# A change to a kernel

A Trainium2 kernel in Tile for eight cores. Each change is traced through the code before it is run; then its result is given, and at the end why.

## The inputs

From the reference program:

~~~python
kernel_name = 'mk_hybrid_d1_jaxref_r8_65cbdb'
~~~

The reference program's inputs, by name, type and shape, before any split over the cores:

~~~text
L0_attn_a_x: bfloat16 [2, 1024, 128]
L0_attn_a_W_qk: bfloat16 [128, 2048]
L0_attn_a_W_out: bfloat16 [1024, 128]
L0_attn_b_W_in: bfloat16 [128, 512]
L0_attn_b_b_in: bfloat16 [512]
L0_attn_b_conv_w: bfloat16 [256, 3]
L0_attn_b_conv_b: bfloat16 [256]
L0_attn_b_W_dt: bfloat16 [256, 64]
L0_attn_b_b_dt: bfloat16 [64]
L0_attn_b_W_B: bfloat16 [256, 64]
L0_attn_b_b_B: bfloat16 [64]
L0_attn_b_W_C: bfloat16 [256, 64]
L0_attn_b_b_C: bfloat16 [64]
L0_attn_b_W_si: bfloat16 [64, 256]
L0_attn_b_b_si: bfloat16 [256]
L0_attn_b_D: bfloat16 [256]
L0_attn_b_W_out: bfloat16 [256, 128]
L0_attn_b_b_out: bfloat16 [128]
L0_ffn_gate_w: bfloat16 [128, 16]
L0_ffn_gate_b: bfloat16 [16]
L0_ffn_shared_wg: bfloat16 [128, 64]
L0_ffn_shared_wu: bfloat16 [128, 64]
L0_ffn_shared_wd: bfloat16 [64, 128]
L0_ffn_experts_wg: bfloat16 [16, 128, 64]
L0_ffn_experts_wu: bfloat16 [16, 128, 64]
L0_ffn_experts_wd: bfloat16 [16, 64, 128]
~~~

## The kernel

This version passes the check below.

~~~python
import contextlib
import concourse.bass as bass
from concourse import mybir
from concourse.expressions import smax
BF = mybir.dt.bfloat16
F32 = mybir.dt.float32
ACT = mybir.ActivationFunctionType
OP = mybir.AluOpType
PSUM = bass.MemoryType.PSUM
ENG = mybir.EngineType
ORDERED = {ENG.PE, ENG.Activation, ENG.DVE, ENG.Pool}
def input_shard_spec():
    return {"L0_attn_a_x": ("core_a", None, None)}
def rsqrt(nc, out, var, half):
    nc.vector.tensor_scalar(out=out, in0=var, scalar1=1e-5, scalar2=None, op0=OP.add)
    nc.gpsimd.tensor_tensor(out=out, in0=out, in1=half, op=OP.pow)
def layer_norm(nc, pool, x, out, half):
    st = pool.tile([128, 2, 6], F32, name="lnst")
    mv = pool.tile([128, 2, 2], F32, name="lnmv")
    rs = pool.tile([128, 2], F32, name="lnrs")
    for t in range(2):
        nc.vector.bn_stats(out=st[:, t, :], in_=x[:, t, :])
        nc.vector.bn_aggr(out=mv[:, t, :], in_=st[:, t, :])
        rsqrt(nc, rs[:, t:t + 1], mv[:, t, 1:2], half[:, 0:1])
    for t in range(2):
        nc.vector.tensor_scalar(out=out[:, t, :], in0=x[:, t, :], scalar1=mv[:, t, 0:1], scalar2=rs[:, t:t + 1], op0=OP.subtract, op1=OP.mult)
def warm_pe(nc, warm, bank, n):
    for k in range(n):
        nc.tensor.matmul(bank, lhsT=warm[:, 0:128], rhs=warm[:], start=True, stop=True)
def kernel(tc, ins, outs):
    nc = tc.nc
    x = ins["L0_attn_a_x"]
    out = outs[0]
    W = {k.replace("L0_attn_a_", "a_").replace("L0_attn_b_", "b_").replace("L0_ffn_", "f_"): (v[:, :, :] if len(v.shape) == 3 else v[:, :] if len(v.shape) == 2 else v[:]) for k, v in ins.items()}
    es = contextlib.ExitStack()
    with es:
        cp = es.enter_context(tc.tile_pool(name="const", bufs=1))
        wk = es.enter_context(tc.tile_pool(name="work", bufs=2))
        js = nc.sync.partition_id() % 4
        xk = cp.tile([128, 8, 128], BF, name="xk")
        xs = x[0].rearrange("(kb p) c -> p kb c", p=128)
        nc.sync.dma_start(out=xk[:, 0:4, :], in_=xs[:, 0:4, :])
        nc.scalar.dma_start(out=xk[:, 4:8, :], in_=xs[:, 4:8, :])
        wqk = cp.tile([128, 2048], BF, name="wqk")
        nc.scalar.dma_start(out=wqk[:, 1024:2048], in_=W["a_W_qk"][:, 1024:2048])
        nc.sync.dma_start(out=wqk[:, 0:1024], in_=W["a_W_qk"][:, 0:1024])
        xo = cp.tile([128, 2, 128], BF, name="xo")
        xv = x[0].rearrange("(i m) c -> i m c", m=128)[:, bass.ds(js * 32, 32), :].rearrange("i (r t) c -> i r (t c)", t=2)
        nc.sync.dma_start(out=xo[:].rearrange("p t c -> p (t c)"), in_=xv)
        def load(name, shape, src):
            t = cp.tile(shape, BF, name=name)
            nc.sync.dma_start(out=t[:], in_=src)
            return t
        wo = load("wo", [128, 8, 128], W["a_W_out"].rearrange("(g r) o -> r g o", r=128))
        win = load("win", [128, 512], W["b_W_in"])
        cwb = cp.tile([128, 256, 3], BF, name="cwb")
        nc.sync.dma_start(out=cwb[:], in_=W["b_conv_w"].rearrange("i k -> (i k)").partition_broadcast(128).rearrange("p (i k) -> p i k", k=3))
        binr = load("binr", [1, 256], W["b_b_in"][0:256].rearrange("(o i) -> o i", o=1))
        convb, bing, binm, Dc, bsi = (load(n, [128, 2], s.rearrange("(h p) -> p h", p=128)) for n, s in (
            ("convb", W["b_conv_b"]), ("bing", W["b_b_in"][256:512]), ("binm", W["b_b_in"][0:256]), ("Dc", W["b_D"]), ("bsi", W["b_b_si"])))
        cw = load("cw", [128, 2, 3], W["b_conv_w"].rearrange("(h p) k -> p h k", p=128))
        bdt = load("bdt", [64, 1], W["b_b_dt"].rearrange("(p o) -> p o", o=1))
        bBr, bCr = (load(n, [1, 64], W["b_b_" + n[1]].rearrange("(o i) -> o i", o=1)) for n in ("bBr", "bCr"))
        wdt, wB, wC = (load("w" + n, [128, 2, 64], W["b_W_" + n].rearrange("(h p) s -> p h s", p=128)) for n in ("dt", "B", "C"))
        wsi = load("wsi", [64, 256], W["b_W_si"])
        wob = load("wob", [128, 2, 128], W["b_W_out"].rearrange("(h p) o -> p h o", p=128))
        bob = load("bob", [128, 128], W["b_b_out"].partition_broadcast(128))
        gw = load("gw", [128, 16], W["f_gate_w"])
        gbias = load("gbias", [128, 16], W["f_gate_b"].partition_broadcast(128))
        swg = load("swg", [128, 64], W["f_shared_wg"])
        swu = load("swu", [128, 64], W["f_shared_wu"])
        swd = load("swd", [64, 128], W["f_shared_wd"])
        ewg = load("ewg", [128, 16, 64], W["f_experts_wg"].rearrange("e d i -> d e i"))
        ewu = load("ewu", [128, 16, 64], W["f_experts_wu"].rearrange("e d i -> d e i"))
        ewd = load("ewd", [128, 8, 128], W["f_experts_wd"].rearrange("(p e) i o -> (e i) p o", e=2))
        hal = cp.tile([128, 8, 16], BF, name="hal")
        allc = cp.tile([64, 8, 16], F32, name="allc")
        every = cp.tile([128, 8, 256], BF, name="every")
        with tc.manual_schedule(engines=ORDERED):
            pid = nc.vector.partition_id()
            jv = pid % 4
            bv = pid // 4
            warm = cp.tile([128, 512], BF, name="warm")
            nc.vector.memset(warm[:], 0.0)
            ident = cp.tile([128, 128], BF, name="ident")
            nc.gpsimd.memset(ident[:], 0.0)
            nc.gpsimd.affine_select(out=ident[:], in_=ident[:], compare_op=OP.not_equal, fill=1.0, base=0, pattern=[[-1, 128]], channel_multiplier=1)
            half = cp.tile([128, 4], F32, name="half")
            nc.gpsimd.memset(half[:], -0.5)
            xn = cp.tile([128, 8, 128], BF, name="xn")
            nc.gpsimd.memset(xn[:, :, 0:1], 1.0)
            cmat = cp.tile([128, 128], BF, name="cmat")
            nc.vector.tensor_copy(out=cmat[:], in_=ident[:])
            nc.vector.memset(cmat[0:1, :], -1.0)
            nc.vector.memset(cmat[0:1, 0:1], 0.0)
            mfull = cp.tile([128, 128], BF, name="mfull")
            nc.gpsimd.memset(mfull[:], 1.0)
            nc.gpsimd.affine_select(out=mfull[:], in_=mfull[:], compare_op=OP.is_ge, fill=0.0, base=0, pattern=[[1, 128]], channel_multiplier=-1)
            mask = cp.tile([128, 2, 2, 16], BF, name="mask")
            def make_mask():
                for k in range(2):
                    nc.vector.tensor_copy(out=mask[:, k, :, :], in_=mfull[:, bass.ds(jv * 32, 32)].rearrange("p (r t) -> p t r", t=2))
            def early_constants():
                nc.gpsimd.memset(sel[:], 0.0)
                sv = sel[:].rearrange("k p (f i) -> k (p f) i", f=2)
                nc.gpsimd.affine_select(out=sv, in_=sv, compare_op=OP.not_equal, fill=1.0, base=0, pattern=[[-1, 16], [0, 64]], channel_multiplier=1)
                nc.gpsimd.tensor_copy(out=identf[:], in_=ident[:])
                prep_steps[0]()
            identf = cp.tile([128, 128], F32, name="identf")
            gwf = cp.tile([128, 16], F32, name="gwf")
            sel = cp.tile([16, 8, 128], BF, name="sel")
            prep = dict(win=win, cwb=cwb, binr=binr, convb=convb, bing=bing, binm=binm, Dc=Dc, bsi=bsi, cw=cw, bdt=bdt, bBr=bBr, bCr=bCr,
                        wdt=wdt, wB=wB, wC=wC, wsi=wsi, wob=wob, bob=bob, ident=ident, half=half, warm=warm)
            x1 = cp.tile([128, 2, 128], F32, name="x1")
            prep_steps = ssm_prep(tc, cp, prep, jv, bv, gw, gwf)
            side = {14 + k: [f] for k, f in enumerate(prep_steps[1:])}
            attention(tc, cp, wk, xk, xn, wqk, wo, ident, cmat, mask, warm, xo, x1, jv, half, make_mask, early_constants, side, identf)
            ffnw = (gwf, gbias, swg, swu, swd, ewg, ewu, ewd, ident, identf, sel, half, warm)
            x2 = cp.tile([128, 2, 128], F32, name="x2")
            x3 = cp.tile([128, 2, 128], F32, name="x3")
            x4 = cp.tile([128, 2, 128], BF, name="x4")
            with tc.collective(replica_groups=[list(range(8))], shared_outs=[hal[:], allc[:], every[:]], sems=3) as cc:
                def gather(k, dst, src):
                    inc = cc.remote_dma_broadcast_einops(dst[:], src, remote_sem=cc.sems[k], repeat="R p f -> S p R f")
                    cc.wait_inc(cc.sems[k], inc, acquire=[dst[:]])
                ffn(tc, wk, x1, x2, ffnw, "f1")
                ssm(tc, wk, x2, x3, prep, lambda s: gather(0, hal, s), lambda s: gather(1, allc, s), hal, allc)
                ffn(tc, wk, x3, x4, ffnw, "f2")
                gather(2, every, x4[:].rearrange("p t c -> p (t c)"))
            ov = out.rearrange("b (i j r t) c -> b j i r (t c)", i=8, j=4, r=16)
            for r in range(8):
                (nc.gpsimd, nc.sync, nc.gpsimd, nc.scalar)[r % 4].dma_start(out=ov[r // 4][r % 4], in_=every[:, r, :])
def attention(tc, cp, wk, xk, xn, wqk, wo, ident, cmat, mask, warm, xo, x1, jv, half, make_mask, early_constants, side, identf):
    nc = tc.nc
    xnT = cp.tile([128, 1024], BF, name="xnT")
    wqT = cp.tile([128, 8, 128], BF, name="wqT")
    wkT = cp.tile([128, 8, 128], BF, name="wkT")
    A = cp.tile([128, 16, 128], BF, name="A")
    Bx = cp.tile([128, 16, 130], BF, name="Bx")
    qA = cp.tile([128, 8, 8, 2, 32], BF, name="qA")
    xq = cp.tile([128, 8, 2, 16], BF, name="xq")
    with tc.tile_pool(name="sp", bufs=4, space=PSUM) as sp, \
            tc.tile_pool(name="up", bufs=2, space=PSUM) as up, \
            tc.tile_pool(name="ptp", bufs=6) as ptp, \
            tc.tile_pool(name="usp", bufs=3) as usp, \
            tc.tile_pool(name="rcp", bufs=4) as rcp:
        def bank(dt=F32):
            return sp.tile([128, 512] if dt == F32 else [128, 1024], dt, name="S")
        copies = {"a": nc.scalar.copy, "v": nc.vector.tensor_copy}
        def wt(dst, off, half, eng):
            wp = bank()
            for k in range(4):
                c = off + (4 * half + k) * 128
                nc.tensor.matmul(wp[:, 128 * k:128 * k + 128], lhsT=wqk[:, c:c + 128], rhs=cmat[:], start=True, stop=True)
            copies[eng](out=dst[:, 4 * half:4 * half + 4, :], in_=wp[:].rearrange("p (a b) -> p a b", b=128))
        def prod(dst, lhs, rhs, g, eng):
            wp = bank()
            for k in range(4):
                h = 8 * (g // 2) + 2 * k + g % 2
                r = slice(64 * (h % 2), 64 * (h % 2) + 64)
                nc.tensor.matmul(wp[:, 128 * k:128 * k + 128], lhsT=lhs[r, h // 2, :], rhs=rhs[r, h // 2, :], start=True, stop=True)
            copies[eng](out=dst[:, 8 * (g // 2) + g % 2:8 * (g // 2) + 8:2, 0:128], in_=wp[:].rearrange("p (a b) -> p a b", b=128))
        def queries(p, eng):
            qp = bank()
            for k in range(2):
                nc.tensor.matmul(qp[:, 256 * k:256 * k + 256], lhsT=A[:, 2 * p + k, :], rhs=xq[:].rearrange("p i t r -> p (i t r)"), start=True, stop=True)
            copies[eng](out=qA[:, p, :, :, :].rearrange("p i h q -> p h i q"), in_=qp[:].rearrange("p (h i q) -> p h i q", h=2, i=8))
        def first_queries():
            for k, eng in ((0, "v"), (1, "a")):
                qp = bank()
                nc.tensor.matmul(qp[:, 0:256], lhsT=A[:, k, :], rhs=xq[:].rearrange("p i t r -> p (i t r)"), start=True, stop=True)
                copies[eng](out=qA[:, 0, :, k, :], in_=qp[:, 0:256].rearrange("p (i q) -> p i q", i=8))
        wps = up.tile([128, 512], F32, name="U")
        def dummies(n):
            for k in range(n):
                nc.tensor.matmul(wps[:], lhsT=warm[:, 0:128], rhs=warm[:], start=True, stop=True)
        dummies(9)
        st = wk.tile([128, 8, 6], F32, name="kst")
        mv = wk.tile([128, 8, 2], F32, name="kmv")
        rs = wk.tile([128, 8], F32, name="krs")
        for hf in range(2):
            g = slice(4 * hf, 4 * hf + 4)
            for k in range(4 * hf, 4 * hf + 4):
                nc.vector.bn_stats(out=st[:, k, :], in_=xk[:, k, :])
            for k in range(4 * hf, 4 * hf + 4):
                nc.vector.bn_aggr(out=mv[:, k, :], in_=st[:, k, :])
            rsqrt(nc, rs[:, g], mv[:, g, 1], half[:])
        def normalize(hf):
            for k in range(4 * hf, 4 * hf + 4):
                nc.vector.tensor_scalar(out=xn[:, k, 1:128], in0=xk[:, k, 1:128], scalar1=mv[:, k, 0:1], scalar2=rs[:, k:k + 1], op0=OP.subtract, op1=OP.mult)
        def trans(hf):
            tp = bank(BF)
            for k in range(4):
                nc.tensor.transpose(out=tp[:, 128 * k:128 * k + 128], in_=xn[:, 4 * hf + k, :], identity=ident[:])
            copies["av"[hf]](out=xnT[:, 512 * hf:512 * hf + 512], in_=tp[:, 0:512])
        wt(wkT, 1024, 0, "a")
        make_mask()
        wt(wqT, 0, 0, "a")
        normalize(0)
        early_constants()
        dummies(2)
        trans(0)
        normalize(1)
        prod(A, wqT, wkT, 0, "a")
        dummies(2)
        trans(1)
        prod(A, wqT, wkT, 1, "a")
        xqs = xnT[:].rearrange("p (i m) -> p i m", m=128)[:, :, bass.ds(jv * 32, 32)].rearrange("p i (r t) -> p i t r", t=2)
        nc.vector.tensor_copy(out=xq[:], in_=xqs)
        dummies(1)
        first_queries()
        nc.gpsimd.memset(Bx[:, :, 128:130], 0.0)
        nc.gpsimd.memset(Bx[0:1, :, 128:129], 1.0)
        blocks = [(p, kbs) for p in range(8) for kbs in ((0,), (7, 1), (6, 2), (5, 3), (4,))]
        S, P, U, UZ = {}, {}, {}, {}
        def score(b, ceil=None):
            p, kbs = blocks[b]
            S[b] = bank()
            o = 0
            for kb in kbs:
                n = 512 - 64 * kb
                nc.tensor.matmul(S[b][:, o:o + n], lhsT=xnT[:, 128 * kb:128 * kb + 128], rhs=qA[:, p, kb:8, :, :].rearrange("p i h q -> p (i h q)"), start=True, stop=True)
                o += n
            P[b] = ptp.tile([128, 512], BF, name="P")
            nc.scalar.activation(out=P[b][:, 0:o], in_=S[b][:, 0:o], func=ACT.Exp, scale=0.125)
            m64 = mask[:].rearrange("p k t r -> p (k t r)")
            if ceil is not None:
                o = 0
                for kb in kbs:
                    nc.vector.tensor_tensor(out=P[b][:, o:o + 64], in0=P[b][:, o:o + 64], in1=ceil[:], op=OP.min)
                    o += 512 - 64 * kb
            elif len(kbs) == 1:
                nc.gpsimd.tensor_tensor(out=P[b][:, 0:64], in0=P[b][:, 0:64], in1=m64, op=OP.mult)
            else:
                n = 512 - 64 * kbs[0]
                d = P[b][:, 0:2 * n].rearrange("p (a c) -> p a c", c=n)[:, :, 0:64]
                nc.gpsimd.tensor_tensor(out=d, in0=d, in1=m64.unsqueeze(1).to_broadcast([128, 2, 64]), op=OP.mult)
        def values(b):
            p, kbs = blocks[b]
            if kbs[0] == 0:
                U[p] = up.tile([128, 512], F32, name="U")
            o = 0
            for kb in kbs:
                n = 512 - 64 * kb
                nc.tensor.matmul(U[p][:, 64 * kb:512], lhsT=xn[:, kb, :], rhs=P[b][:, o:o + n], start=(kb == 0), stop=(kb == 4), skip_group_check=True)
                o += n
            if kbs[0] == 4:
                us = usp.tile([128, 4, 8, 16], BF, name="us")
                nc.vector.tensor_copy(out=us[:].rearrange("p a i r -> p i a r"), in_=U[p][:].rearrange("p (i a r) -> p i a r", i=8, a=4))
                UZ[p] = us
        def project(p, k):
            h = 2 * p + k
            zt = up.tile([128, 2, 129], F32, name="Z")
            for t in range(2):
                nc.tensor.matmul(zt[:, t, :], lhsT=UZ[p][:, 2 * k + t, :, :].rearrange("p i r -> p (i r)"), rhs=Bx[:, h, 0:129], start=True, stop=True)
            rc = rcp.tile([128, 2], F32, name="rc")
            nc.vector.reciprocal(out=rc[:], in_=zt[:, :, 128])
            for t in range(2):
                nc.vector.scalar_tensor_tensor(out=x1[:, t, :], in0=zt[:, t, 0:128], scalar=rc[:, t:t + 1], in1=(xo if h == 0 else x1)[:, t, :], op0=OP.mult, op1=OP.add)
        for b in range(3):
            score(b)
        extra = {0: [lambda: queries(1, "v")], 1: [lambda: prod(Bx, wkT, wo, 0, "v")], 2: [lambda: prod(Bx, wkT, wo, 1, "v")],
                 3: [lambda: wt(wkT, 1024, 1, "a")], 4: [lambda: wt(wqT, 0, 1, "v")], 5: [lambda: queries(2, "v")],
                 7: [lambda: prod(A, wqT, wkT, 2, "a")], 8: [lambda: queries(3, "v")], 9: [lambda: prod(A, wqT, wkT, 3, "a")],
                 11: [lambda: prod(Bx, wkT, wo, 2, "a")], 12: [lambda: prod(Bx, wkT, wo, 3, "v")]}
        for p in range(4, 8):
            extra.setdefault(5 * p - 7, []).append(lambda p=p: queries(p, "v"))
        for b, fs in side.items():
            extra.setdefault(b, []).extend(fs)
        flag = {}
        def norm_products(g):
            if g == 0:
                flag["G"] = bank()
            for h in range(8 * g, 8 * g + 8):
                nc.tensor.matmul(flag["G"][:, 0:128], lhsT=A[:, h, :], rhs=A[:, h, :], start=(h == 0), stop=(h == 15), skip_group_check=True)
        def norm_trace():
            sq = wk.tile([128, 128], F32, name="sq")
            flag["tr"] = wk.tile([128, 1], F32, name="tr")
            nc.vector.scalar_tensor_tensor(out=sq[:], in0=flag["G"][:, 0:128], scalar=1.0, in1=identf[:], op0=OP.mult, op1=OP.mult, accum_out=flag["tr"][:])
        def norm_flag():
            one = bank()
            nc.tensor.matmul(one[0:1, 0:1], lhsT=flag["tr"][:], rhs=onesf[:], start=True, stop=True)
            fi = wk.tile([1, 1], mybir.dt.int32, name="fi")
            nc.vector.tensor_scalar(out=fi[:], in0=one[0:1, 0:1], scalar1=16.0, scalar2=None, op0=OP.is_le)
            flag["fi"] = fi
        def norm_load():
            flag["v"] = nc.values_load(flag["fi"][:], engines=list(ORDERED), min_val=0, max_val=1)
        onesf = wk.tile([128, 1], F32, name="onesf")
        nc.gpsimd.memset(onesf[:], 1.0)
        extra.setdefault(29, []).append(lambda: norm_products(0))
        extra.setdefault(30, []).append(lambda: norm_products(1))
        extra.setdefault(30, []).append(norm_trace)
        extra.setdefault(31, []).append(norm_flag)
        extra.setdefault(34, []).append(norm_load)
        for b in range(len(blocks)):
            for f in extra.get(b, []):
                f()
            if b + 3 < len(blocks):
                score(b + 3)
            values(b)
            if b >= 7 and b % 5 in (2, 3):
                project(b // 5 - 1, b % 5 - 2)
        def next_table():
            nc.scalar.activation(out=warm[0:1, 1:2], in_=P[len(blocks) - 1][0:1, 0:1], func=ACT.Silu)
        next_table()
        for k in range(2):
            project(7, k)
        def subtract_maxima():
            kidx = cp.tile([128, 1024], F32, name="kidx")
            nc.gpsimd.iota(kidx[:], pattern=[[1, 1024]], base=0, channel_multiplier=0, allow_small_or_imprecise_dtypes=True)
            trow = cp.tile([1, 2, 8, 16], F32, name="trow")
            nc.vector.tensor_copy(out=trow[:].rearrange("p t i r -> p i t r"), in_=kidx[0:1, :].rearrange("p (i m) -> p i m", m=128)[:, :, bass.ds(jv * 32, 32)].rearrange("p i (r t) -> p i t r", t=2))
            later = cp.tile([128, 2, 1024], F32, name="later")
            for t in range(2):
                tk = bank()
                nc.tensor.matmul(tk[:, 0:1], lhsT=trow[:, t, :, :].rearrange("p i r -> p (i r)"), rhs=onesf[0:1, :], start=True, stop=True)
                tok = rcp.tile([128, 1], F32, name="tok")
                nc.vector.tensor_scalar(out=tok[:], in0=tk[:, 0:1], scalar1=0.5, scalar2=None, op0=OP.add)
                nc.vector.tensor_scalar(out=later[:, t, :], in0=kidx[:], scalar1=tok[:], scalar2=-1e30, op0=OP.is_gt, op1=OP.mult)
            for p in range(8):
                for k in range(2):
                    for t in range(2):
                        qs = qA[:, p, :, k, 16 * t:16 * t + 16]
                        qc = ptp.tile([128, 8, 16], BF, name="qc")
                        nc.vector.tensor_copy(out=qc[:], in_=qs)
                        ms = ptp.tile([128, 1024], F32, name="ms")
                        for hf in range(2):
                            sb = bank()
                            nc.tensor.matmul(sb[:], lhsT=qc[:].rearrange("p i r -> p (i r)"), rhs=xnT[:, 512 * hf:512 * hf + 512], start=True, stop=True)
                            nc.vector.tensor_tensor(out=ms[:, 512 * hf:512 * hf + 512], in0=sb[:], in1=later[:, t, 512 * hf:512 * hf + 512], op=OP.add)
                        m = rcp.tile([128, 1], F32, name="m")
                        nc.vector.reduce_max(out=m[:], in_=ms[:], axis=mybir.AxisListType.X)
                        mt = bank()
                        nc.tensor.matmul(mt[0:1, 0:128], lhsT=m[:], rhs=identf[:], start=True, stop=True)
                        nc.vector.tensor_scalar(out=qA[0:1, p, :, k, 16 * t:16 * t + 16], in0=mt[0:1, 0:128].rearrange("p (i r) -> p i r", r=16), scalar1=-1.0, scalar2=None, op0=OP.mult)
        with tc.If(flag["v"] > 0):
            subtract_maxima()
            ceil = cp.tile([128, 64], BF, name="ceil")
            nc.vector.tensor_scalar(out=ceil[:], in0=mask[:].rearrange("p k t r -> p (k t r)"), scalar1=3e38, scalar2=None, op0=OP.mult)
            for b in range(len(blocks)):
                score(b, ceil)
                values(b)
                if b % 5 == 4:
                    for k in range(2):
                        project(b // 5, k)
            next_table()
def ffn(tc, wk, xin, xout, weights, name):
    nc = tc.nc
    gwf, gbias, swg, swu, swd, ewg, ewu, ewd, ident, identf, sel, half, warm = weights
    with tc.tile_pool(name=name + "s", bufs=1) as fp, \
            tc.tile_pool(name=name + "w", bufs=4) as fw, \
            tc.tile_pool(name=name + "p", bufs=6, space=PSUM) as ps, \
            tc.tile_pool(name=name + "q", bufs=1, space=PSUM) as ps1:
        def bank():
            return ps.tile([128, 512], F32, name="k")
        yp = ps1.tile([128, 2, 128], F32, name="yp")
        ys = ps1.tile([128, 2, 128], F32, name="ys")
        warm_pe(nc, warm, bank()[:], 9)
        h = fp.tile([128, 2, 128], F32, name="h")
        layer_norm(nc, wk, xin, h, half)
        hT = fp.tile([128, 256], BF, name="hT")
        hTf = fp.tile([128, 256], F32, name="hTf")
        tps = [bank() for t in range(2)]
        for t in range(2):
            nc.tensor.transpose(out=tps[t][:, 0:128], in_=h[:, t, :], identity=identf[:])
        cs = [slice(0, 128), slice(128, 256)]
        nc.vector.tensor_copy(out=hTf[:, cs[0]], in_=tps[0][:, 0:128])
        nc.scalar.copy(out=hT[:, cs[1]], in_=tps[1][:, 0:128])
        nc.vector.tensor_copy(out=hTf[:, cs[1]], in_=tps[1][:, 0:128])
        nc.scalar.copy(out=hT[:, cs[0]], in_=tps[0][:, 0:128])
        rp = bank()
        for t in range(2):
            nc.tensor.matmul(rp[:, 16 * t:16 * t + 16], lhsT=hTf[:, cs[t]], rhs=gwf[:], start=True, stop=True)
        sh = bank()
        nc.tensor.matmul(sh[0:64, 0:256], lhsT=swg[:], rhs=hT[:], start=True, stop=True)
        nc.tensor.matmul(sh[0:64, 256:512], lhsT=swu[:], rhs=hT[:], start=True, stop=True)
        gu = {}
        def up(q):
            gu[q] = (bank(), bank())
            for w, dst in ((ewg, gu[q][0]), (ewu, gu[q][1])):
                for k in range(2):
                    p = 2 * q + k
                    nc.tensor.matmul(dst[:, 256 * k:256 * k + 256], lhsT=w[:, 2 * p:2 * p + 2, :].rearrange("p a b -> p (a b)"), rhs=hT[:], start=True, stop=True)
        sg, ag = {}, {}
        def silu(q):
            sg[q] = fw.tile([128, 512], BF, name="sg")
            nc.scalar.activation(out=sg[q][:], in_=gu[q][0][:], func=ACT.Silu)
        def times_u(q, eng):
            ag[q] = fw.tile([128, 512], BF, name="ag")
            eng.tensor_tensor(out=ag[q][:], in0=sg[q][:], in1=gu[q][1][:], op=OP.mult)
        up(0)
        up(1)
        z = fp.tile([128, 2, 16], F32, name="z")
        nc.vector.tensor_tensor(out=z[:], in0=rp[:, 0:32].rearrange("p (t e) -> p t e", t=2), in1=gbias[:].unsqueeze(1).to_broadcast([128, 2, 16]), op=OP.add)
        th = fp.tile([128, 2, 16], F32, name="th")
        nc.scalar.activation(out=th[:], in_=z[:], func=ACT.Tanh, scale=0.5)
        nc.gpsimd.tensor_scalar(out=th[:], in0=th[:], scalar1=0.5, scalar2=0.5, op0=OP.mult, op1=OP.add)
        sgs = fp.tile([64, 256], BF, name="sgs")
        nc.scalar.activation(out=sgs[:], in_=sh[0:64, 0:256], func=ACT.Silu)
        res = fp.tile([128, 2, 128], F32, name="res")
        nc.gpsimd.tensor_tensor(out=res[:], in0=xin[:], in1=h[:], op=OP.add)
        top = fp.tile([128, 2, 8], F32, name="top")
        rep = fp.tile([128, 2, 16], F32, name="rep")
        for t in range(2):
            nc.vector.max(out=top[:, t, :], in_=z[:, t, :])
        nc.vector.memset(top[:, :, 2:8], -3e38)
        for t in range(2):
            nc.vector.match_replace(out=rep[:, t, :], in_to_replace=top[:, t, :], in_values=z[:, t, :], imm_value=3e38)
        den = fp.tile([128, 2], F32, name="den")
        G = fp.tile([128, 2, 16], BF, name="G")
        for t in range(2):
            nc.vector.scalar_tensor_tensor(out=G[:, t, :], in0=rep[:, t, :], scalar=3e38, in1=th[:, t, :], op0=OP.is_ge, op1=OP.mult, accum_out=den[:, t:t + 1])
        silu(0)
        silu(1)
        gp = ps.tile([128, 1024], BF, name="k")
        for t in range(2):
            nc.tensor.transpose(out=gp[0:16, 128 * t:128 * t + 128], in_=G[:, t, :], identity=ident[:])
        up(2)
        times_u(0, nc.vector)
        GT = fp.tile([16, 256], BF, name="GT")
        nc.vector.tensor_copy(out=GT[:], in_=gp[0:16, 0:256])
        silu(2)
        asd = fp.tile([64, 256], BF, name="asd")
        nc.vector.tensor_tensor(out=asd[:], in0=sgs[:], in1=sh[0:64, 256:512], op=OP.mult)
        bc = {}
        def gate(q):
            bc[q] = bank()
            for k in range(2):
                nc.tensor.matmul(bc[q][:, 256 * k:256 * k + 256], lhsT=sel[:, 2 * q + k, :], rhs=GT[:], start=True, stop=True)
        gate(0)
        up(3)
        times_u(1, nc.vector)
        gate(1)
        for t in range(2):
            nc.tensor.matmul(ys[:, t, :], lhsT=asd[:, cs[t]], rhs=swd[:], start=(t == 0), stop=(t == 1), skip_group_check=True)
        a, gb = {}, {}
        def times_gate(q, eng):
            a[q] = fw.tile([128, 512], BF, name="a")
            eng.tensor_tensor(out=a[q][:], in0=ag[q][:], in1=gb[q][:], op=OP.mult)
        def copy_gate(q):
            gb[q] = fw.tile([128, 512], BF, name="gb")
            nc.scalar.copy(out=gb[q][:], in_=bc[q][:])
        def down(q):
            for k in range(2):
                for t in range(2):
                    nc.tensor.matmul(yp[:, t, :], lhsT=a[q][:, 256 * k + 128 * t:256 * k + 128 * t + 128], rhs=ewd[:, 2 * q + k, :], start=(q == 1 and k == 0 and t == 0), stop=(q == 3 and k == 1), skip_group_check=True)
        copy_gate(0)
        silu(3)
        times_gate(0, nc.gpsimd)
        copy_gate(1)
        times_u(2, nc.vector)
        times_gate(1, nc.vector)
        gate(2)
        copy_gate(2)
        times_u(3, nc.vector)
        down(1)
        gate(3)
        copy_gate(3)
        times_gate(2, nc.vector)
        nc.vector.tensor_scalar(out=den[:], in0=den[:], scalar1=1e-37, scalar2=None, op0=OP.max)
        down(0)
        down(2)
        times_gate(3, nc.vector)
        nc.vector.reciprocal(out=den[:], in_=den[:])
        nc.vector.tensor_tensor(out=res[:], in0=ys[:], in1=res[:], op=OP.add)
        down(3)
        for t in range(2):
            nc.vector.scalar_tensor_tensor(out=xout[:, t, :], in0=yp[:, t, :], scalar=den[:, t:t + 1], in1=res[:, t, :], op0=OP.mult, op1=OP.add)
def ssm_prep(tc, cp, d, jv, bv, gw, gwf):
    nc = tc.nc
    T = lambda shape, dt, name: d.setdefault(name, cp.tile(shape, dt, name=name))
    wtap, btap, fb = T([128, 3, 256], BF, "wtap"), T([1, 3, 256], BF, "btap"), T([128, 12], F32, "fb")
    wBh, bBh, woh = T([128, 2, 64], BF, "wBh"), T([1, 64], BF, "bBh"), T([128, 2, 128], BF, "woh")
    o64, c64, ones = T([64, 64], BF, "o64"), T([64, 64], BF, "c64"), T([1, 256], BF, "ones")
    zc, am, ast = T([64, 33], F32, "zc"), T([64, 8, 32], F32, "am"), T([64, 8, 32], F32, "ast")
    vfull, vhalo, vneg = T([128, 4, 8, 2], BF, "vfull"), T([128, 8, 2], BF, "vhalo"), T([1, 8, 2], BF, "vneg")
    wsic = T([64, 256], BF, "wsic")
    def constants():
        nc.gpsimd.memset(o64[:], 1.0 / 64)
        nc.gpsimd.tensor_tensor(out=c64[:], in0=d["ident"][0:64, 0:64], in1=o64[:], op=OP.subtract)
        nc.gpsimd.memset(ones[:], 1.0)
        nc.gpsimd.memset(zc[:], 0.0)
        nc.gpsimd.memset(am[:, :, 0:1], 0.0)
        nc.gpsimd.memset(ast[:], 0.0)
        nc.gpsimd.memset(vfull[:], 1.0)
        nc.gpsimd.memset(vfull[:, 0, 0, :], 0.0)
    def registers():
        d["off"] = nc.vector.snap(smax(16 * (bv * 4 + (jv + 3) % 4) - 2 * smax(1 - jv, 0), 0), min_val=0, max_val=112)
        d["b4"] = nc.vector.snap(bv * 4, min_val=0, max_val=4)
        d["jv"] = nc.vector.snap(jv, min_val=0, max_val=3)
        nc.vector.tensor_copy(out=vhalo[:], in_=vfull[:, bass.ds(d["jv"], 1), :, :].rearrange("p o i r -> p (o i) r"))
        nc.vector.tensor_scalar(out=vneg[:], in0=vhalo[0:1], scalar1=1.0, scalar2=None, op0=OP.subtract)
    def taps(k):
        nc.vector.tensor_tensor(out=wtap[:, k, :], in0=d["win"][:, 0:256], in1=d["cwb"][:, :, k], op=OP.mult)
        if k < 2:
            nc.vector.tensor_tensor(out=btap[:, k, :], in0=d["binr"][:], in1=d["cwb"][0:1, :, k], op=OP.mult)
    def halves():
        nc.vector.tensor_scalar(out=wBh[:], in0=d["wB"][:], scalar1=0.5, scalar2=None, op0=OP.mult)
        nc.vector.tensor_scalar(out=bBh[:], in0=d["bBr"][:], scalar1=0.5, scalar2=None, op0=OP.mult)
        nc.vector.tensor_scalar(out=woh[:], in0=d["wob"][:], scalar1=0.5, scalar2=None, op0=OP.mult)
    def biases(k):
        ts = nc.vector.tensor_scalar
        if k == 0:
            nc.vector.tensor_tensor(out=fb[:, 10:12], in0=d["cw"][:, :, 0], in1=d["cw"][:, :, 1], op=OP.add)
            ts(out=fb[:, 6:8], in0=d["bing"][:], scalar1=0.5, scalar2=None, op0=OP.mult)
        elif k == 1:
            nc.vector.tensor_tensor(out=fb[:, 10:12], in0=fb[:, 10:12], in1=d["cw"][:, :, 2], op=OP.add)
            ts(out=fb[0:64, 8:9], in0=d["bdt"][:], scalar1=0.5, scalar2=None, op0=OP.mult)
        elif k == 2:
            nc.vector.tensor_tensor(out=fb[:, 10:12], in0=fb[:, 10:12], in1=d["binm"][:], op=OP.mult)
            nc.vector.tensor_copy(out=fb[:, 2:4], in_=d["Dc"][:])
            nc.vector.tensor_copy(out=gwf[:], in_=gw[:])
        else:
            nc.vector.tensor_tensor(out=fb[:, 0:2], in0=fb[:, 10:12], in1=d["convb"][:], op=OP.add)
            nc.vector.tensor_copy(out=fb[:, 4:6], in_=d["bsi"][:])
    return ([constants, registers] + [lambda k=k: taps(k) for k in range(3)] + [halves] + [lambda k=k: biases(k) for k in range(4)])
def ssm(tc, wk, x2, x3, w, send_halo, send_state, hal, allc):
    nc = tc.nc
    fb, am, ast, zc, woh = w["fb"], w["am"], w["ast"], w["zc"], w["woh"]
    with tc.tile_pool(name="ss", bufs=1) as sp, tc.tile_pool(name="ssp", bufs=1, space=PSUM) as ps:
        wsp = ps.tile([64, 256], F32, name="pA")
        nc.tensor.matmul(wsp[:], lhsT=w["c64"][:], rhs=w["wsi"][:], start=True, stop=True)
        nc.scalar.copy(out=w["wsic"][:], in_=wsp[:])
        warm_pe(nc, w["warm"], ps.tile([128, 512], F32, name="pE")[:], 6)
        h = sp.tile([128, 2, 128], BF, name="h")
        layer_norm(nc, wk, x2, h, w["half"])
        tp = ps.tile([128, 2, 128], BF, name="pB")
        for t in range(2):
            nc.tensor.transpose(out=tp[:, t, :], in_=h[:, t, :], identity=w["ident"][:])
        hm = sp.tile([128, 8, 2], BF, name="hm")
        nc.vector.tensor_copy(out=hm[:].rearrange("p i t -> p t i"), in_=tp[:].rearrange("p t (i r) -> p t i r", r=16)[:, :, :, 15])
        send_halo(hm[:].rearrange("p i t -> p (i t)"))
        x2b = sp.tile([128, 2, 128], F32, name="x2b")
        nc.gpsimd.tensor_tensor(out=x2b[:], in0=x2[:], in1=w["bob"][:].unsqueeze(1).to_broadcast([128, 2, 128]), op=OP.add)
        hT = sp.tile([128, 8, 34], BF, name="hT")
        nc.scalar.copy(out=hT[:, :, 2:34].rearrange("p i (r t) -> p t i r", t=2), in_=tp[:].rearrange("p t (i r) -> p t i r", r=16))
        xp = [ps.tile([128, 8, 32], F32, name="pC"), ps.tile([128, 8, 32], F32, name="pG")]
        xm = sp.tile([128, 2, 256], BF, name="xm")
        nc.vector.tensor_tensor(out=hT[:, :, 0:2], in0=hal[:].rearrange("p a b -> p (a b)")[:, bass.ds(w["off"], 16)].rearrange("p (i r) -> p i r", r=2), in1=w["vhalo"][:], op=OP.mult)
        for hh in range(2):
            c = slice(128 * hh, 128 * hh + 128)
            for k in (2, 1, 0):
                nc.tensor.matmul(xp[hh][:, :, 2 - k:32], lhsT=w["wtap"][:, k, c], rhs=hT[:, :, 2:32 + k], start=(k == 2), stop=False, skip_group_check=True)
                if k < 2:
                    nc.tensor.matmul(xp[hh][:, :, 0:2 - k], lhsT=w["btap"][:, k, c], rhs=w["vneg"][:, :, k:2], start=False, stop=False, skip_group_check=True)
            for k in (1, 0):
                nc.tensor.matmul(xp[hh][:, :, 0:2 - k], lhsT=w["wtap"][:, k, c], rhs=hT[:, :, k:2], start=False, stop=(k == 0), skip_group_check=True)
            nc.scalar.activation(out=xm[:, hh, :], in_=xp[hh][:].rearrange("p i r -> p (i r)"), func=ACT.Silu, bias=fb[:, hh:hh + 1])
        bp = ps.tile([64, 256], F32, name="pE")
        cpp = ps.tile([64, 256], F32, name="pF")
        nc.tensor.matmul(bp[:], lhsT=w["bBh"][:], rhs=w["ones"][:], start=True, stop=False)
        nc.tensor.matmul(cpp[:], lhsT=w["bCr"][:], rhs=w["ones"][:], start=True, stop=False)
        gp = ps.tile([128, 2, 256], F32, name="pD")
        tg = sp.tile([128, 2, 256], BF, name="tg")
        dp = ps.tile([64, 256], F32, name="pA")
        for dst, wt in ((dp, "wdt"), (bp, "wBh"), (cpp, "wC")):
            for hh in range(2):
                nc.tensor.matmul(dst[:], lhsT=w[wt][:, hh, :], rhs=xm[:, hh, :], start=(hh == 0 and dst is dp), stop=(hh == 1))
        for hh in range(2):
            nc.tensor.matmul(gp[:, hh, :], lhsT=w["win"][:, 256 + 128 * hh:384 + 128 * hh], rhs=hT[:, :, 2:34], start=True, stop=True)
        t_ = sp.tile([64, 8, 32], F32, name="t_")
        fl = lambda v: v.rearrange("p i r -> p (i r)")
        nc.scalar.activation(out=fl(t_[:]), in_=dp[:], func=ACT.Tanh, scale=0.5, bias=fb[0:64, 8:9])
        bt = sp.tile([64, 8, 32], F32, name="bt")
        pl = sp.tile([64, 2, 8, 32], F32, name="pl")
        nc.vector.tensor_scalar(out=am[:, :, 1:32], in0=t_[:, :, 1:32], scalar1=-0.5, scalar2=0.5, op0=OP.mult, op1=OP.add)
        nc.gpsimd.tensor_scalar(out=ast[:, :, 0:1], in0=t_[:, :, 0:1], scalar1=-0.5, scalar2=0.5, op0=OP.mult, op1=OP.add)
        nc.vector.scalar_tensor_tensor(out=fl(bt[:]), in0=fl(t_[:]), scalar=1.0, in1=bp[:], op0=OP.add, op1=OP.mult)
        nc.vector.tensor_tensor_scan(out=fl(pl[:, 0]), data0=fl(am[:]), data1=fl(ast[:]), initial=0.0, op0=OP.mult, op1=OP.add)
        nc.vector.tensor_tensor_scan(out=fl(pl[:, 1]), data0=fl(am[:]), data1=fl(bt[:]), initial=0.0, op0=OP.mult, op1=OP.add)
        mine = sp.tile([64, 2, 8], F32, name="mine")
        nc.vector.tensor_copy(out=mine[:], in_=pl[:, :, :, 31])
        send_state(mine[:].rearrange("p a i -> p (a i)"))
        dx = sp.tile([128, 2, 256], BF, name="dx")
        qx = sp.tile([128, 2, 256], BF, name="qx")
        for hh in range(2):
            nc.scalar.activation(out=tg[:, hh, :], in_=gp[:, hh, :], func=ACT.Tanh, scale=0.5, bias=fb[:, 6 + hh:7 + hh])
        for hh in range(2):
            nc.scalar.activation(out=dx[:, hh, :], in_=xm[:, hh, :], func=ACT.Identity, scale=fb[:, 2 + hh:3 + hh], bias=fb[:, 4 + hh:5 + hh])
        sg = sp.tile([128, 2, 256], BF, name="sg")
        nc.vector.tensor_scalar(out=sg[:], in0=tg[:], scalar1=1.0, scalar2=None, op0=OP.add)
        nc.vector.tensor_tensor(out=qx[:], in0=dx[:], in1=sg[:], op=OP.mult)
        pc = sp.tile([64, 16, 4], F32, name="pc")
        nc.vector.tensor_copy(out=pc[:], in_=allc[:, bass.ds(w["b4"], 4), :].rearrange("p j f -> p f j"))
        nc.vector.tensor_tensor_scan(out=zc[:, 1:33], data0=pc[:, 0:8, :].rearrange("p i j -> p (i j)"), data1=pc[:, 8:16, :].rearrange("p i j -> p (i j)"), initial=0.0, op0=OP.mult, op1=OP.add)
        cin = sp.tile([64, 8], F32, name="cin")
        nc.vector.tensor_tensor(out=cin[:], in0=ast[:, :, 0], in1=zc[:, 0:32].rearrange("p (i j) -> p i j", j=4)[:, :, bass.ds(w["jv"], 1)].rearrange("p i o -> p (i o)"), op=OP.mult)
        nc.vector.tensor_tensor(out=bt[:, :, 0], in0=bt[:, :, 0], in1=cin[:], op=OP.add)
        stt = sp.tile([64, 8, 32], F32, name="stt")
        nc.vector.tensor_tensor_scan(out=fl(stt[:]), data0=fl(am[:]), data1=fl(bt[:]), initial=0.0, op0=OP.mult, op1=OP.add)
        y = sp.tile([64, 256], BF, name="y")
        nc.vector.tensor_tensor(out=y[:], in0=fl(stt[:]), in1=cpp[:], op=OP.mult)
        qo = ps.tile([128, 2, 128], F32, name="pD")
        for t in range(2):
            for hh in range(2):
                nc.tensor.matmul(qo[:, t, :], lhsT=qx[:, hh, t:256:2], rhs=woh[:, hh, :], start=(hh == 0), stop=(hh == 1))
        warm_pe(nc, w["warm"], ps.tile([128, 512], F32, name="pB")[:], 6)
        yc = ps.tile([64, 256], F32, name="pA")
        nc.tensor.matmul(yc[:], lhsT=w["c64"][:], rhs=y[:], start=True, stop=True)
        sip = ps.tile([128, 2, 256], F32, name="pC")
        for hh in range(2):
            nc.tensor.matmul(sip[:, hh, :], lhsT=w["wsic"][:, 128 * hh:128 * hh + 128], rhs=y[:], start=True, stop=True)
        y3 = sp.tile([128, 2, 256], BF, name="y3")
        ysq = sp.tile([64, 256], BF, name="ysq")
        nc.scalar.activation(out=ysq[:], in_=yc[:], func=ACT.Square)
        nc.vector.tensor_tensor(out=x2b[:], in0=qo[:], in1=x2b[:], op=OP.add)
        vp = ps.tile([128, 2], F32, name="pE")
        for t in range(2):
            nc.tensor.matmul(vp[:, t:t + 1], lhsT=ysq[:, t:256:2], rhs=w["o64"][:, 0:1], start=(t == 0), stop=(t == 1), skip_group_check=True)
        rs = sp.tile([128, 2], F32, name="rs")
        nc.vector.tensor_tensor(out=y3[:, 0, :], in0=sip[:, 0, :], in1=sg[:, 0, :], op=OP.mult)
        rsqrt(nc, rs[:], vp[:], w["half"][:, 0:2])
        nc.vector.tensor_tensor(out=y3[:, 1, :], in0=sip[:, 1, :], in1=sg[:, 1, :], op=OP.mult)
        yo = ps.tile([128, 2, 128], F32, name="pF")
        for t in range(2):
            for hh in range(2):
                nc.tensor.matmul(yo[:, t, :], lhsT=y3[:, hh, t:256:2], rhs=woh[:, hh, :], start=(hh == 0), stop=(hh == 1))
        for t in range(2):
            nc.vector.scalar_tensor_tensor(out=x3[:, t, :], in0=yo[:, t, :], scalar=rs[:, t:t + 1], in1=x2b[:, t, :], op0=OP.mult, op1=OP.add)
~~~

## The check

Each version is built for the chip and then run in the instruction-level simulator with its race detector on. The run must end, and the outputs must be finite and agree with the reference within bounds. A version can fail by a data race, a semaphore race, a deadlock, NaN or inf, wrong values, a read of memory that it has not written, or a refusal by the build. The simulator fills memory that was never written with NaN and refuses most reads of bytes that still belong to an earlier tile. Tile gives a tile its slot at its first write; tiles of one tag take their slots in the order in which the code first writes them, while other ready work may be reordered; a deadlock over slots is found when the kernel is built.

## Change 1, to the kernel above

~~~diff
--- before.py
+++ after.py
@@ -213,7 +213,7 @@
         nc.gpsimd.memset(Bx[0:1, :, 128:129], 1.0)
         blocks = [(p, kbs) for p in range(8) for kbs in ((0,), (7, 1), (6, 2), (5, 3), (4,))]
         S, P, U, UZ = {}, {}, {}, {}
-        def score(b, ceil=None):
+        def score(b):
             p, kbs = blocks[b]
             S[b] = bank()
             o = 0
@@ -224,12 +224,7 @@
             P[b] = ptp.tile([128, 512], BF, name="P")
             nc.scalar.activation(out=P[b][:, 0:o], in_=S[b][:, 0:o], func=ACT.Exp, scale=0.125)
             m64 = mask[:].rearrange("p k t r -> p (k t r)")
-            if ceil is not None:
-                o = 0
-                for kb in kbs:
-                    nc.vector.tensor_tensor(out=P[b][:, o:o + 64], in0=P[b][:, o:o + 64], in1=ceil[:], op=OP.min)
-                    o += 512 - 64 * kb
-            elif len(kbs) == 1:
+            if len(kbs) == 1:
                 nc.gpsimd.tensor_tensor(out=P[b][:, 0:64], in0=P[b][:, 0:64], in1=m64, op=OP.mult)
             else:
                 n = 512 - 64 * kbs[0]
@@ -249,14 +244,15 @@
                 nc.vector.tensor_copy(out=us[:].rearrange("p a i r -> p i a r"), in_=U[p][:].rearrange("p (i a r) -> p i a r", i=8, a=4))
                 UZ[p] = us
         def project(p, k):
-            h = 2 * p + k
+            normalized_output(UZ[p], k, Bx[:, 2 * p + k, 0:129], xo if p + k == 0 else x1)
+        def normalized_output(us, k, bh, acc):
             zt = up.tile([128, 2, 129], F32, name="Z")
             for t in range(2):
-                nc.tensor.matmul(zt[:, t, :], lhsT=UZ[p][:, 2 * k + t, :, :].rearrange("p i r -> p (i r)"), rhs=Bx[:, h, 0:129], start=True, stop=True)
+                nc.tensor.matmul(zt[:, t, :], lhsT=us[:, 2 * k + t, :, :].rearrange("p i r -> p (i r)"), rhs=bh, start=True, stop=True)
             rc = rcp.tile([128, 2], F32, name="rc")
             nc.vector.reciprocal(out=rc[:], in_=zt[:, :, 128])
             for t in range(2):
-                nc.vector.scalar_tensor_tensor(out=x1[:, t, :], in0=zt[:, t, 0:128], scalar=rc[:, t:t + 1], in1=(xo if h == 0 else x1)[:, t, :], op0=OP.mult, op1=OP.add)
+                nc.vector.scalar_tensor_tensor(out=x1[:, t, :], in0=zt[:, t, 0:128], scalar=rc[:, t:t + 1], in1=acc[:, t, :], op0=OP.mult, op1=OP.add)
         for b in range(3):
             score(b)
         extra = {0: [lambda: queries(1, "v")], 1: [lambda: prod(Bx, wkT, wo, 0, "v")], 2: [lambda: prod(Bx, wkT, wo, 1, "v")],
@@ -284,7 +280,7 @@
             nc.vector.tensor_scalar(out=fi[:], in0=one[0:1, 0:1], scalar1=16.0, scalar2=None, op0=OP.is_le)
             flag["fi"] = fi
         def norm_load():
-            flag["v"] = nc.values_load(flag["fi"][:], engines=list(ORDERED), min_val=0, max_val=1)
+            flag["v"] = nc.values_load(flag["fi"][:], engines=list(ORDERED) + [ENG.SP], min_val=0, max_val=1)
         onesf = wk.tile([128, 1], F32, name="onesf")
         nc.gpsimd.memset(onesf[:], 1.0)
         extra.setdefault(29, []).append(lambda: norm_products(0))
@@ -300,12 +296,12 @@
             values(b)
             if b >= 7 and b % 5 in (2, 3):
                 project(b // 5 - 1, b % 5 - 2)
-        def next_table():
-            nc.scalar.activation(out=warm[0:1, 1:2], in_=P[len(blocks) - 1][0:1, 0:1], func=ACT.Silu)
-        next_table()
+        def next_table(after):
+            nc.scalar.activation(out=warm[0:1, 1:2], in_=after, func=ACT.Silu)
+        next_table(P[len(blocks) - 1][0:1, 0:1])
         for k in range(2):
             project(7, k)
-        def subtract_maxima():
+        def with_maxima():
             kidx = cp.tile([128, 1024], F32, name="kidx")
             nc.gpsimd.iota(kidx[:], pattern=[[1, 1024]], base=0, channel_multiplier=0, allow_small_or_imprecise_dtypes=True)
             trow = cp.tile([1, 2, 8, 16], F32, name="trow")
@@ -317,12 +313,18 @@
                 tok = rcp.tile([128, 1], F32, name="tok")
                 nc.vector.tensor_scalar(out=tok[:], in0=tk[:, 0:1], scalar1=0.5, scalar2=None, op0=OP.add)
                 nc.vector.tensor_scalar(out=later[:, t, :], in0=kidx[:], scalar1=tok[:], scalar2=-1e30, op0=OP.is_gt, op1=OP.mult)
-            for p in range(8):
+            ceil = cp.tile([128, 64], BF, name="ceil")
+            nc.vector.tensor_scalar(out=ceil[:], in0=mask[:].rearrange("p k t r -> p (k t r)"), scalar1=3e38, scalar2=None, op0=OP.mult)
+            nc.vector.tensor_copy(out=x1[:], in_=xo[:])
+            with tc.For_i(0, 8, 1) as p:
+                qp = ptp.tile([128, 8, 2, 32], BF, name="qp")
+                nc.vector.tensor_copy(out=qp[:], in_=qA[:, bass.ds(p, 1), :, :, :].rearrange("p o i h q -> p (o i) h q"))
+                bp = ptp.tile([128, 2, 130], BF, name="bp")
+                nc.vector.tensor_copy(out=bp[:], in_=Bx[:, bass.ds(2 * p, 2), :])
                 for k in range(2):
                     for t in range(2):
-                        qs = qA[:, p, :, k, 16 * t:16 * t + 16]
                         qc = ptp.tile([128, 8, 16], BF, name="qc")
-                        nc.vector.tensor_copy(out=qc[:], in_=qs)
+                        nc.vector.tensor_copy(out=qc[:], in_=qp[:, :, k, 16 * t:16 * t + 16])
                         ms = ptp.tile([128, 1024], F32, name="ms")
                         for hf in range(2):
                             sb = bank()
@@ -332,18 +334,23 @@
                         nc.vector.reduce_max(out=m[:], in_=ms[:], axis=mybir.AxisListType.X)
                         mt = bank()
                         nc.tensor.matmul(mt[0:1, 0:128], lhsT=m[:], rhs=identf[:], start=True, stop=True)
-                        nc.vector.tensor_scalar(out=qA[0:1, p, :, k, 16 * t:16 * t + 16], in0=mt[0:1, 0:128].rearrange("p (i r) -> p i r", r=16), scalar1=-1.0, scalar2=None, op0=OP.mult)
+                        nc.vector.tensor_scalar(out=qp[0:1, :, k, 16 * t:16 * t + 16], in0=mt[0:1, 0:128].rearrange("p (i r) -> p i r", r=16), scalar1=-1.0, scalar2=None, op0=OP.mult)
+                Up = up.tile([128, 512], F32, name="U")
+                for kb in range(8):
+                    n = 512 - 64 * kb
+                    sb = bank()
+                    nc.tensor.matmul(sb[:, 0:n], lhsT=xnT[:, 128 * kb:128 * kb + 128], rhs=qp[:, kb:8, :, :].rearrange("p i h q -> p (i h q)"), start=True, stop=True)
+                    pb = ptp.tile([128, 512], BF, name="P")
+                    nc.scalar.activation(out=pb[:, 0:n], in_=sb[:, 0:n], func=ACT.Exp, scale=0.125)
+                    nc.vector.tensor_tensor(out=pb[:, 0:64], in0=pb[:, 0:64], in1=ceil[:], op=OP.min)
+                    nc.tensor.matmul(Up[:, 64 * kb:512], lhsT=xn[:, kb, :], rhs=pb[:, 0:n], start=(kb == 0), stop=(kb == 7), skip_group_check=True)
+                us = usp.tile([128, 4, 8, 16], BF, name="us")
+                nc.vector.tensor_copy(out=us[:].rearrange("p a i r -> p i a r"), in_=Up[:].rearrange("p (i a r) -> p i a r", i=8, a=4))
+                for k in range(2):
+                    normalized_output(us, k, bp[:, k, 0:129], x1)
         with tc.If(flag["v"] > 0):
-            subtract_maxima()
-            ceil = cp.tile([128, 64], BF, name="ceil")
-            nc.vector.tensor_scalar(out=ceil[:], in0=mask[:].rearrange("p k t r -> p (k t r)"), scalar1=3e38, scalar2=None, op0=OP.mult)
-            for b in range(len(blocks)):
-                score(b, ceil)
-                values(b)
-                if b % 5 == 4:
-                    for k in range(2):
-                        project(b // 5, k)
-            next_table()
+            with_maxima()
+            next_table(x1[0:1, 0, 0:1])
 def ffn(tc, wk, xin, xout, weights, name):
     nc = tc.nc
     gwf, gbias, swg, swu, swd, ewg, ewu, ewd, ident, identf, sel, half, warm = weights
~~~

### Trace

1. Hunks in order.
 - `score` loses its `ceil` argument and the `OP.min` branch. The main path keeps the Pool mask multiply.
 - `project` now calls `normalized_output(us, k, bh, acc)`: tags "Z" and "rc", tile `x1`.
 - `norm_load` adds `ENG.SP` to the engines that load the flag.
 - `next_table` takes its source operand as an argument.
 - `subtract_maxima` becomes `with_maxima`: `ceil` moves inside, `x1` is reset from `xo`, and `for p in range(8)` becomes `tc.For_i(0, 8, 1)`. New tags in `ptp` are "qp" [128,8,2,32] BF and "bp" [128,2,130] BF.
 - The row of maxima goes to `qp` instead of `qA`. The second attention pass sits in the same loop: tags "U", "S", "P", "us", "Z".
 - The `If` body is `with_maxima()` and `next_table(x1[0:1, 0, 0:1])`.

2. `score` on the main path. Forty blocks formerly ran with `ceil=None`, so they took the `len(kbs) == 1` or the two-block arm; those arms are unchanged. The only caller that passed `ceil` was in the `If`, and it is gone. Closed.

3. `project` on the main path. For p=0, k=0, `p + k == 0` selects `xo`; p=0, k=1 selects `x1`; p=7, k=1 selects `x1`. The old test was `h == 0` with h=2p+k, true only for p=k=0. Since p and k are nonnegative, the tests agree. `Bx[:, 2 * p + k, 0:129]` is the same operand. Both t halves occupy 1032 bytes of one bank; t=1's start clears bits, but t=0 is complete and receives no further matmul. Closed.

4. Why SP? Tile's default back edge of a `For_i` is a barrier over all engines, so all five must enter the `If`. `ORDERED` is PE, Activation, DVE and Pool; adding SP gives five. Would SP otherwise branch on an unloaded register? The new list writes it. `fi` is written by DVE's `tensor_scalar(... op0=OP.is_le)` at trip 31 and loaded at trip 34, a dependency Tile tracks. Could SP block on `fi` while an input load needed for `fi` waits behind it? The loads are traced earlier, each into its own `cp` tile with no slot wait, and `fi` depends on them, so no order that respects the dependencies has that cycle. Output DMAs on SP come after the block. Closed.

5. Can cores disagree over the branch? The flag comes from `A`, a product of `wqk` with itself, and the only sharded input in `input_shard_spec` is x. Cores agree. Even a disagreement would only delay one core, because the collective comes afterwards. The comparison `is_le` with 16.0 sends small norms into the block; both sides compute the same attention, so the loop must be traced as taken.

6. `x1` at the block's start. Before it, `project(7, k)` has accumulated sixteen heads into `x1`. `nc.vector.tensor_copy(out=x1[:], in_=xo[:])` overwrites all of [128,2,128] with the residual, bf16 to fp32. In the loop, `acc` is always `x1`: p=0 adds heads 0 and 1, p=3 adds 6 and 7, p=7 adds 14 and 15. No head is counted twice and the old sum is lost by design. The in-place `scalar_tensor_tensor` has equal input and output addresses element by element. Closed.

7. Dynamic slices. `qA[:, bass.ds(p, 1), ...]` covers index 0, 3 and 7 on those trips, out of 8. `Bx[:, bass.ds(2 * p, 2), :]` covers 0..1, 6..7 and 14..15, out of 16. Both are read by DVE copies into fixed tiles, so PE operands hold no loop register. Shapes: `(o i)` merges 1×8 to 8, matching `qp`; the other is [128,2,130], matching `bp`. Every `qA` pair was filled by `first_queries` or by `queries(1..7)`; every `Bx` head by `prod(Bx, ...)` for g=0..3 plus the two memsets of columns 128:130. No unwritten byte is read.

8. The maxima. For (k,t), `qc` copies `qp[:, :, k, 16t:16t+16]`, then PE scores 1024 keys in two 512-column banks, DVE adds `later` and reduces, and PE transposes through `mt`. The write `qp[0:1, :, k, 16t:16t+16]` touches the slice already copied and no other (k,t). Was row 0 zero beforehand? `cmat[0:1, 0:1]` is 0 and column 0 of `ident` below is 0, so column 0 of the transposed weights and of `A` is zero, and with it row 0 of the queries; `xn` column 0 is 1, so row 0 of `xnT` is one. The score then becomes s − max as intended. Since `qp` is a fresh copy, no earlier trip contaminates it.

9. Second pass order. For kb=0, n=512, columns 0:512 of `Up`, start true; kb=4 gives n=256, columns 256:512; kb=7 gives n=64, columns 448:512, stop true. The start matmul covers the whole 2 KiB bank, and the Trainium skill's PSUM page says later matmuls without the flag add where the bit is set. All bits are set by kb=0. Other tiles sit in other banks, so no second group clears them.

10. The mask. Within each kb the first 64 columns are i=kb with (h, q), q=(t, r): the layout of `mask` as (k t r). `ceil` is 0 or about 3e38, representable in bf16. A future key whose exponential is large is cut to 0 by `min` before PE reads `pb`. Columns beyond 64 are later query blocks, where every key of kb is allowed. The unmasked scores are at most about zero, so `exp` stays bounded. Each query has its own largest allowed score present, so the denominator is not zero.

11. Output layout. `Up` columns are (i, h, t, r), viewed `(i a r)` with a=2h+t; `us[:, 2k+t]` picks head k and token parity t. `bp[:, k, 0:129]` has 1 at row 0, column 128, giving the sum. Correct.

12. Slots in the loop. "S" has 4 banks, "U" 2 and "Z" 2: eight banks, as before. Per trip "S" gets 8 score tiles, 4 `mt` and 8 more, each consumed soon after production; none is held while four more are demanded. "P" gets 8 tiles over 6 slots: pb 6 needs slot 0, last read by kb=0's values matmul, which PE issues before kb=6's score. "U" gets one, "Z" two. Does a previous trip still own a slot? The default back edge is a drain and barrier. No circular wait appears. SBUF growth is 6×1024 plus about 6×520 bytes, small; a rough total stays well under 208 KiB.

13. Is an outside tile still held at loop entry? `P[39]`'s last readers are its values matmul and the first `next_table`; `UZ[7]`'s are `project(7, k)`. All are traced before the `If`, so their releases do not depend on anything inside it.

14. `next_table(x1[0:1, 0, 0:1])`: ACT reads a finite fp32 element from DVE after the loop and writes `warm[0:1, 1:2]`. Later warm-up matmuls write tiles whose result nobody reads. The value is finite. ACT moves from Exp in the loop to Silu; the Trainium skill's ScalarE page says a pass of the compiler puts a load before every activation that needs one.

15. Operand rules. Matmul inputs are SBUF, outputs PSUM, N at most 512. Each DVE operation has at most one PSUM input: `sb` with `later`, `zt` with `acc`. Pool touches only `kidx`. All partitions start at 0, so no quadrant mismatch arises.

16. Weighing. No step leaves a fault. The riskiest accesses are the register-indexed reads of `qA` and `Bx` in a loop nested in the `If`; `ds(2 * p, 2)` ending at 15 closes bounds, and the added `ENG.SP` closes the branch for the barrier. What remains is how the builder treats a loop inside a conditional under a manual schedule, which the printed lines do not show. The forecast is a pass.

Verdict before the run: it passes the check (chance of passing: 77 in 100).

### Result

The version passed the check.

## Why change 1 passed

A near version deadlocked:

~~~text
concourse.bass_interp.DeadlockException: Deadlock detected!
Tile P_992 (needed by I-917, BassTileLoopBlock from kernel.py::319) is waiting for a slot of tag 'P' (without tag= or offset=, a tile's tag is its name) of pool 'ptp' (bufs=6); only 1 of that tag's slots is held (by P_857), but this control-flow block can't start until as many are free as its body uses.
If the tiles on a line above must be live at the same time, raise bufs= for their tag or give some of them another tag.
Core 0, ins I-1054, InstActivation from kernel.py::300 deadlocked waiting for instruction I-917, BassTileLoopBlock from kernel.py::319 to start in instruction I-1054
[cut]
~~~

From that version to this one:

~~~diff
--- before.py
+++ after.py
@@ -297,7 +297,7 @@
             if b >= 7 and b % 5 in (2, 3):
                 project(b // 5 - 1, b % 5 - 2)
-        def next_table():
-            nc.scalar.activation(out=warm[0:1, 1:2], in_=P[len(blocks) - 1][0:1, 0:1], func=ACT.Silu)
-        next_table()
+        def next_table(after):
+            nc.scalar.activation(out=warm[0:1, 1:2], in_=after, func=ACT.Silu)
+        next_table(P[len(blocks) - 1][0:1, 0:1])
         for k in range(2):
             project(7, k)
@@ -351,5 +351,5 @@
         with tc.If(flag["v"] > 0):
             with_maxima()
-            next_table()
+            next_table(x1[0:1, 0, 0:1])
 def ffn(tc, wk, xin, xout, weights, name):
     nc = tc.nc
~~~

The place most likely to break is a hold on `ptp` across the new loop. Each trip of `with tc.For_i(0, 8, 1) as p:` allocates eight "P" tiles over six slots. The near version's message states the deciding rule: the control-flow block "can't start until as many are free as its body uses", and one slot, held by P_857, was enough to stop it.

That version called `next_table()` after the loop, and the function read `P[len(blocks) - 1][0:1, 0:1]`. The loop allocates its probabilities as `pb` and never rebinds `P[39]`, so the call still read the main path's last tile. P_857 is likely that tile, since the message does not map its name to a list index. Its slot could be freed only after activation I-1054, which waits for loop block I-917 to start, while I-917 waits for the slot.

Here `next_table(P[len(blocks) - 1][0:1, 0:1])` runs before the `If`. After the loop `next_table(x1[0:1, 0, 0:1])` reads a `cp` tile, so nothing after the loop reads an older "P" tile.

The kernel before the change kept `next_table()` after its repeat pass safely: `score(b, ceil)` rebound `P[39]`, and its block loop was unrolled Python with no loop block.

On a chip. No chip run of this version is shown, and a pass in the simulator leaves that open.

The trace in hindsight. The forecast was right. Step 13 decided it: `P[39]`'s last readers are its values matmul and the first `next_table`, both ahead of the `If`, so the release depends on nothing inside. Step 12's counts hold: eight "P" tiles over six slots, 20 "S" tiles per trip, 1024 and 520 bytes per tile. Neither step stated that a loop block waits for its slots before starting; the message supplies that. The doubt left in step 16, a loop inside a conditional under the manual schedule, is settled for the build. Which arm the check's inputs take is not printed.

To carry over. When an unrolled pass becomes a `For_i`, check every read that must stay after the loop, here by the manual schedule, for a tile of a tag the body also allocates: an older tile kept alive by such a read stops the loop from getting its slots if the body needs all of them.
